# A change to a kernel

A Trainium2 kernel in raw Bass. Each change is traced through the code before it is run; then its result is given, and at the end why.

## The inputs

From the reference program:

~~~python
kernel_name = 'mk_adaln_d1_jaxref_r2_60d3a0'
~~~

The reference program's inputs, by name, type and shape:

~~~text
L0_attn_hidden_states: float32 [1, 8192, 512]
L0_attn_Wq: float32 [512, 512]
L0_attn_bq: float32 [512]
L0_attn_Wk: float32 [512, 512]
L0_attn_bk: float32 [512]
L0_attn_Wv: float32 [512, 512]
L0_attn_bv: float32 [512]
L0_attn_Wo: float32 [512, 512]
L0_attn_bo: float32 [512]
L0_ffn_Wv: float32 [512, 512]
L0_ffn_bv: float32 [512]
L0_ffn_Wg: float32 [8, 512]
L0_ffn_bg: float32 [8]
L0_ffn_Wp: float32 [8, 8, 512]
L0_ffn_alpha: float32 []
L0_ffn_g_r: float32 [8]
L0_ffn_b_r: float32 [8]
L0_ffn_g_c: float32 [8]
L0_ffn_b_c: float32 [8]
L0_ffn_W1: float32 [8, 32, 512]
L0_ffn_b1: float32 [8, 32]
L0_ffn_W2: float32 [8, 512, 32]
L0_ffn_b2: float32 [8, 512]
L0_c: float32 [1, 512]
L0_wmod: float32 [512, 3072]
~~~

## The kernel

This version passes the check below. Parts that the changes do not touch are left out, as marked.

~~~python
from contextlib import ExitStack
import concourse.bass as bass
from concourse import mybir
ALU = mybir.AluOpType
ACT = mybir.ActivationFunctionType
AX = mybir.AxisListType
F32 = mybir.dt.float32
F32R = mybir.dt.float32r
P = 128
D = 512
KB = D // P
HEADS = 16
DH = D // HEADS
# ... lines 14 to 18 left out
C = HID + PV + E
# ... lines 20 to 32 left out
def f32(ap):
    return ap.bitcast(F32)
# ... lines 35 to 55 left out
def build(nc, x, Wq, bq, Wk, bk, Wv, bv, Wo, bo, fWv, fbv, Wg, bg, Wp, alpha, g_r, b_r, g_c, b_c,
# ... lines 57 to 67 left out
    with ctx:
        def sb(name, shape, dt=F32, stack=ctx):
            return stack.enter_context(nc.sbuf_tensor(name, shape, dt))
        def sem(name):
            return ctx.enter_context(nc.semaphore(name))
        ps = ctx.enter_context(nc.psum_tensor("ps", [P, 8, D], F32))
        ident = sb("ident", [P, P])
# ... lines 75 to 77 left out
        half = sb("half", [P, 2 * E])
        raw_v = sb("raw_v", [P, KB, D])
        bo_ga = sb("bo_ga", [P, D])
        bvp_col = sb("bvp_col", [P, KB])
# ... lines 82 to 87 stand in the diff
        wvT = sb("wvT", [P, KB, D])
        woT = raw_v
        sb_col = sb("sb_col", [P, KB])
        cb1_col = sb("cb1_col", [P, KB])
        small = sb("small", [P, 2])
        qf = sb("qf", [P, 2, D])
        out_t = qf
        xin = sb("xin", [P, 2, D])
        stats = sb("stats", [P, 2, 6])
        mv = sb("mv", [P, 2, 2])
        veps = sb("veps", [P, 2])
        rstd = sb("rstd", [P, 2])
        xn = sb("xn", [P, 2, D])
# ... lines 101 to 108 stand in the diff
        v_lo = sb("v_lo", [P, KB, D], F32R)
        c_hi = sb("c_hi", [P, KB, C], F32R)
        c_lo = sb("c_lo", [P, KB, C], F32R)
        w2_hi = sb("w2_hi", [P, 2, D], F32R)
# ... lines 113 to 128 left out
        wtmp = sb("wtmp", [P, 2, D], F32, early)
        catT = sb("catT", [P, KB, CG * DH], F32, early)
        acc_c = sb("acc_c", [P, C], F32, early)
        wq_hi = sb("wq_hi", [P, KB, D], F32R, early)
        wq_lo = sb("wq_lo", [P, KB, D], F32R, early)
        wk_hi = sb("wk_hi", [P, KB, D], F32R, early)
        wk_lo = sb("wk_lo", [P, KB, D], F32R, early)
        bk_row = sb("bk_row", [P, D], F32, early)
        bq_row = sb("bq_row", [P, D], F32, early)
        xn_hi = sb("xn_hi", [P, 2, D], F32R, early)
        xn_lo = sb("xn_lo", [P, 2, D], F32R, early)
        zk = sb("zk", [P, 2, D], F32, early)
        xq = sb("xq", [P, 2, D], F32, early)
# ... lines 142 to 199 left out
        outer = x1[:, 5 * D:6 * D].rearrange("p (b n) -> p b n", n=P)
        late.close()
        c_in = sem("c_in")
# ... lines 203 to 214 stand in the diff
        v_in = sem("v_in")
        o_in = sem("o_in")
        fv_in = sem("fv_in")
# ... lines 218 to 223 left out
        pool_step = sem("pool_step")
        dve_const = sem("dve_const")
        dve_step = sem("dve_step")
# ... lines 227 to 232 stand in the diff
        mt_dve = sem("mt_dve")
        mt_act = sem("mt_act")
        kvm_done = sem("kvm_done")
# ... lines 236 to 239 left out
        prep_hi = sem("prep_hi")
        prep_taken = sem("prep_taken")
# ... lines 242 to 248 left out
        xn_done = sem("xn_done")
        xnh_done = sem("xnh_done")
        xnl_done = sem("xnl_done")
        xTb_done = sem("xTb_done")
        xTh_done = sem("xTh_done")
        xTl_done = sem("xTl_done")
# ... lines 255 to 332 left out
        bank_xT = ps[:, 4, :]
        bank_k, bank_q = ps[:, 6, :], ps[:, 7, :]
        bank_qaT, bank_x2T = ps[:, 4, :], ps[:, 5, :]
        def bank_y(h):
            return ps[:, h, :]
        def bank_o(h):
            return ps[:, 2 + 4 * h, :]
        def bank_f(h):
# ... lines 341 to 346 stand in the diff
        BANK["bq"] = 3
        IN_LOOP = len(JOBS)
        JOBS += ["ks", "kv", "g0", "g1", "g2", "g3"]
        BANK.update(zip(JOBS[IN_LOOP:], (5, 6, 0, 1, 2, 3)))
        JOB = {j: n for n, j in enumerate([j for j in JOBS if j[0] != "o" and j[:2] != "w2"])}
        SUMMED = {j: n for n, j in enumerate([j for step_jobs in PREP.values() for j in step_jobs
# ... lines 353 to 355 left out
        TAKE = {j: n for n, j in enumerate([j for j in JOBS if j not in SUMMED])}
        def bank(j):
            return ps[:, BANK[j], :]
        def bank_free(eng, j):
            before = [k for k in JOBS[:JOBS.index(j)] if BANK[k] == BANK[j]]
            if before and before[-1] in TAKE:
                eng.wait_ge(prep_taken, TAKE[before[-1]] + 1)
# ... lines 363 to 365 left out
                   + [j for j in JOBS if j[:2] in ("fv", "w2") or j[0] == "u"] + ["g0", "g1", "g2", "g3"])
        HI = {j: n for n, j in enumerate(HI_JOBS)}
        TMP_JOBS = [j for j in HI_JOBS if j[0] in "fw"]
# ... lines 369 to 375 stand in the diff
            return slice(DH * i, DH * (i + 1))
        def slab(raw, b):
            return raw.rearrange("p (g j f) -> p g j f", j=KB, f=DH)[:, :, b, :]
        def groups(row):
            return row.rearrange("p (g t) -> p g t", t=DH)
        def quarters(row):
# ... lines 382 to 387 stand in the diff
            sp.dma_start(c_col[:, 0, :], c.rearrange("a (p b) -> p (a b)", p=P)).then_inc(c_in, 16)
            sp.dma_start(xin[:, 0, :], xt[rows(0), :]).then_inc(x_in[0], 16)
            wm = wmod.rearrange("(p b) (v n) -> p b v n", p=P, n=D)
# ... lines 391 to 407 stand in the diff
                    v = MOD2_LOADS[i]
                    sp.wait_ge(prep_psum, JOB["sa"] + 1)
                    if v >= 2:
                        sp.wait_ge(mod2_done, KB * (v - 1))
                    sp.dma_start(wm_in[:, v % 2, :, :], wm[:, :, v + 2, :]).then_inc(wmv_in[v], 16)
                if i == T:
                    sp.wait_ge(xn_done, T)
# ... lines 415 to 420 left out
                if i == 3:
                    sp.wait_ge(rows_cleared, 2)
                    for n, src in enumerate((bv, fbv)):
                        for q in range(KB):
                            sp.dma_start(col_in[DH * q:DH * q + 1, n, :],
                                         src.rearrange("(a n) -> a n", a=1)[:, q * P:(q + 1) * P]).then_inc(rows_in, 16)
                    for row, src in ((bo_ga, bo), (fbv_row, fbv)):
                        row_load(row[:], src, rows_in)
                if i in (4, 5, 7, 8):
                    n = (4, 5, 7, 8).index(i)
                    cols = slice(n * P, (n + 1) * P)
                    sp.dma_start(raw_cat[quarter(n), 0:E, :], W1[:, :, cols].rearrange("e i f -> i e f")).then_inc(cat_in, 16)
                    sp.dma_start(raw_cat[quarter(n), E:E + PV // DH, :],
                                 Wp[:, :, cols].rearrange("(g e) q f -> (e q) g f", g=PV // DH)).then_inc(cat_in, 16)
                    sp.dma_start(raw_cat[DH * n:DH * n + E, CG - 1, :], Wg[:, cols]).then_inc(cat_in, 16)
# ... lines 436 to 438 left out
                if i in (14, 15):
                    sp.dma_start(raw_w2[:, i - 14, :],
                                 W2[4 * (i - 14):4 * (i - 13), :, :].rearrange("e (t g) i -> (e t) (g i)", t=DH)).then_inc(w2_in, 16)
                if i == 16:
                    sp.dma_start(bcat[:, 0:HID], b1.rearrange("(a e) i -> a (e i)", a=1).to_broadcast([P, HID])).then_inc(w2_in, 16)
# ... lines 444 to 446 left out
                    sp.dma_start(al[:, 0:1], alpha.to_broadcast([P, 1])).then_inc(w2_in, 16)
# ... lines 448 to 458 left out
            def bx_load(j):
                sp.dma_start(xin[:], xt[pair_rows(j), :].rearrange("(h p) d -> p h d", p=P)).then_inc(bx_in, 16)
            def q_load(j):
                wait_count(sp, q_back, 64 * j)
                for i in range(KB):
                    sp.dma_start(q_of(j)[DH * i:DH * (i + 1), :].rearrange("p (n f) -> p n f", f=P),
                                 q_dram[pair_rows(j), i * P:(i + 1) * P].rearrange("(n t) f -> t n f", t=DH)).then_inc(q_back, 16)
            def step(i, s):
                if live(i + 2, T) and not (isinstance(i, int) and i < 0):
                    sp.wait_ge(xn_done, i + 3)
                    sp.dma_start(xn_dram[rows(i + 2), :], xn[:, s, :]).then_inc(xn_out[s], 16)
                if live(i + 4, T):
                    wait_count(sp, xn_done, i + 3)
                    sp.dma_start(xin[:, s, :], xt[rows(i + 4), :]).then_inc(x_in[s], 16)
# ... lines 473 to 475 left out
                if live(i + 2, T) and not (isinstance(i, int) and i < 0):
                    sp.wait_ge(xn_out[s], bounced(i + 2, s))
                    sp.wait_ge(xTb_done, i + 1)
                    for c4 in range(KB):
                        sp.dma_start(xq[DH * c4:DH * (c4 + 1), s, :].rearrange("p (g f) -> p g f", f=P),
                                     xn_dram[rows(i + 2), c4 * P:(c4 + 1) * P].rearrange("(g t) f -> t g f", t=DH)).then_inc(xq_in[s], 16)
# ... lines 482 to 502 left out
        def _(pool):
            steps = [0]
            def link(ins):
                steps[0] += 1
                ins.then_inc(pool_step, 1)
                pool.wait_ge(pool_step, steps[0])
            link(nc.gpsimd.memset(ident[:], 0.0))
            nc.gpsimd.affine_select(out=ident[:], in_=ident[:], compare_op=ALU.not_equal, fill=1.0,
                                    base=0, pattern=[[-1, P]], channel_multiplier=1).then_inc(pool_const, 1)
            link(nc.gpsimd.memset(headmask[:], 1.0))
            hm = headmask[:].rearrange("p (g d) -> p g d", d=DH)
            link(nc.gpsimd.affine_select(out=hm, in_=hm, compare_op=ALU.is_ge, fill=0.0, base=0,
                                         pattern=[[-DH, P // DH], [0, DH]], channel_multiplier=1))
            nc.gpsimd.affine_select(out=hm, in_=hm, compare_op=ALU.is_ge, fill=0.0, base=DH - 1,
                                    pattern=[[DH, P // DH], [0, DH]], channel_multiplier=-1).then_inc(pool_const, 1)
            nc.gpsimd.memset(col_in[:], 0.0).then_inc(rows_cleared, 1)
            nc.gpsimd.memset(raw_cat[:, CG - 1, :], 0.0).then_inc(rows_cleared, 1)
# ... lines 520 to 528 stand in the diff
                                            ALU.pow).then_inc(rstd_done, 1)
                if live(i, T):
                    pool.wait_ge(kf_done, i + 1)
                    wait_count(pool, ks_done, i)
                    nc.gpsimd.tensor_tensor(ks_acc[:], ks_acc[:], kf[:, s, :], ALU.add).then_inc(ks_done, 1)
# ... lines 534 to 541 stand in the diff
                wait_count(pool, x1_done, 2 * j)
                nc.gpsimd.tensor_tensor(xb[:], xin[:], bo_ga[:].unsqueeze(1).to_broadcast([P, 2, D]),
                                        ALU.add).then_inc(xb_done, 1)
            pool.wait_ge(weights_ready, 1)
# ... lines 546 to 554 left out
            def q_times_ks(j):
                pool.wait_ge(q_back, 64 * (j + 1))
                wait_count(pool, den_done, j)
                nc.gpsimd.tensor_tensor(qks[:].rearrange("p h (g f) -> p (h g) f", f=P),
                                        q_of(j).rearrange("p (n f) -> p n f", f=P),
                                        ks_q[:].unsqueeze(1).to_broadcast([P, 2 * KB, P]),
# ... lines 561 to 566 left out
            def row_scale(j):
                pool.wait_ge(bveps_done, j + 1)
                wait_count(pool, x2_done, 2 * j)
                nc.gpsimd.tensor_tensor(rstd[:], veps[:], neg_half[:, 0:2], ALU.pow).then_inc(brstd_done, 1)
                pool.wait_ge(brstd_done, j + 1)
                nc.gpsimd.tensor_tensor(shift[:], neg_mean[:], rstd[:], ALU.mult).then_inc(shift_done, 1)
# ... lines 573 to 591 left out
        def _(act):
            act.wait_ge(c_in, 16)
            nc.scalar.activation(c_col[:, 1, :], c_col[:, 0, :], ACT.Exp, scale=-1.0).then_inc(c_exp, 1)
            def hi_scaled(j, dst, col):
                act.wait_ge(prep_psum, JOB[j] + 1)
                nc.scalar.activation(dst, bank(j)[:, 0:dst.shape[1]], ACT.Copy, scale=col).then_inc(prep_hi, 1)
            def hi_tmp(j, dst):
                act.wait_ge(prep_tmp, TMP[j] + 1)
                nc.scalar.copy(dst, wtmp[:, TMP[j] % 2, :]).then_inc(prep_hi, 1)
            def prepare(i, n):
                for j in prep_job(i, n):
                    b = int(j[-1]) if j[-1].isdigit() else 0
                    if j in ("ga", "gb"):
                        act.wait_ge(prep_psum, JOB[j] + 1)
                        nc.scalar.copy(wtmp[:, 1, :], bank(j)).then_inc(prep_taken, 1)
# ... lines 607 to 612 left out
                    elif j == "bc":
                        act.wait_ge(w2_in, 16 * SMALL_LOADS)
                        nc.scalar.activation(al[:, 1:2], al[:, 0:1], ACT.Exp, scale=-1.0).then_inc(al_exp, 1)
            def xT_high(i, s):
                act.wait_ge(xTb_done, i + 2)
                wait_count(act, xTl_done, i)
                wait_count(act, q_psum, i)
                nc.scalar.copy(xT_hi[:, 1 - s, :], bank_xT).then_inc(xTh_done, 1)
            def xn_high(i, s):
# ... lines 622 to 637 stand in the diff
                if live(i - 1, T):
                    act.wait_ge(zq_done, i)
                    wait_count(act, qf_done, i - 2)
                    nc.scalar.activation(exp_q[:, 1 - s, :], zq[:, 1 - s, :], ACT.Relu, scale=-1.0).then_inc(rq_done, 1)
                    act.wait_ge(rq_done, i)
                    nc.scalar.activation(exp_q[:, 1 - s, :], exp_q[:, 1 - s, :], ACT.Exp, scale=-1.0).then_inc(eq_done, 1)
                prepare(i, 0)
                if live(i, T):
                    act.wait_ge(zk_done, i + 1)
                    wait_count(act, kf_done, i - 1)
                    nc.scalar.activation(exp_k[:, s, :], zk[:, s, :], ACT.Relu, scale=-1.0).then_inc(rk_done, 1)
                    act.wait_ge(rk_done, i + 1)
                    nc.scalar.activation(exp_k[:, s, :], exp_k[:, s, :], ACT.Exp, scale=-1.0).then_inc(ek_done, 1)
# ... lines 651 to 655 left out
                    nc.scalar.copy(k_hi[:, s, :], kf[:, s, :]).then_inc(kh_done, 1)
# ... lines 657 to 663 left out
            for b in (2, 3):
                nc.scalar.activation(mt[b].rearrange("p (j i d) -> p i j d", i=KB, j=KB),
                                     ps[:, b, :].rearrange("p (i j d) -> p i j d", i=KB, j=KB), ACT.Copy,
                                     scale=ca4_col[:, b:b + 1]).then_inc(mt_act, 1)
            for b in range(KB):
                act.wait_ge(prep_psum, JOB[f"g{b}"] + 1)
                nc.scalar.copy(g_hi[:, b, :], bank(f"g{b}")).then_inc(prep_hi, 1)
            def x2T_high(j, h):
# ... lines 672 to 674 left out
                nc.scalar.copy(xT_hi[:, h, :], bank_x2T).then_inc(x2Th_done, 1)
            def qT_high(j, h):
# ... lines 677 to 680 left out
                nc.scalar.copy(qT_hi[:, h, :], qTf[:, h, :]).then_inc(qTh_done, 1)
            def den_plus_eps(j):
                act.wait_ge(den_done, j + 1)
                wait_count(act, zr_done, j)
                nc.scalar.activation(den_eps[:], den[:], ACT.Copy, bias=1e-6).then_inc(deneps_done, 1)
            def aT_high(j, h):
# ... lines 687 to 692 left out
                nc.scalar.copy(aT_hi[:, h, :], bank_qaT[:, 0:2 * P]).then_inc(aTh_done, 1)
            def functions(j):
                act.wait_ge(zf_done, 2 * j + 2)
                wait_count(act, c2_done, j)
                nc.scalar.activation(sq[:], zf[:, :, HID:HID + PV], ACT.Square, scale=PD ** -0.5).then_inc(sq_done, 1)
                wait_count(act, hz_done, j)
                nc.scalar.activation(th[:], zf[:, :, 0:HID], ACT.Tanh, scale=0.5).then_inc(th_done, 1)
# ... lines 700 to 703 left out
            def deviations(j, h):
# ... lines 705 to 707 left out
                nc.scalar.activation(neg_mean[:, h:h + 1], row_sum[:, h:h + 1], ACT.Copy,
                                     scale=-1.0 / D).then_inc(neg_mean_done, 1)
# ... lines 710 to 713 left out
            def variances_eps(j):
                act.wait_ge(sq_sum_done, 2 * j + 2)
                wait_count(act, brstd_done, j)
                nc.scalar.activation(veps[:], sq_sum[:], ACT.Copy, bias=EPS, scale=1.0 / D).then_inc(bveps_done, 1)
            def normalised(j, h):
                act.wait_ge(shift_done, j + 1)
                nc.scalar.activation(xn[:, h, :], x1_of(j, h), ACT.Identity, bias=shift[:, h:h + 1],
                                     scale=rstd[:, h:h + 1]).then_inc(x2_done, 1)
# ... lines 722 to 750 left out
        def _(dve):
            steps = [0]
            def link(ins):
                steps[0] += 1
                ins.then_inc(dve_step, 1)
                dve.wait_ge(dve_step, steps[0])
# ... lines 757 to 760 left out
            def statistics(i, s):
                dve.wait_ge(x_in[s], landed(i, s))
                nc.vector.bn_stats(stats[:, s, :], xin[:, s, :]).then_inc(stats_done, 1)
                dve.wait_ge(stats_done, i + 1)
            def mean_var(i, s):
                nc.vector.bn_aggr(mv[:, s, :], stats[:, s, :]).then_inc(mv_done, 1)
            def var_eps(i, s):
                dve.wait_ge(mv_done, i + 1)
                nc.vector.tensor_scalar(veps[:, s:s + 1], mv[:, s, 1:2], EPS, None, ALU.add).then_inc(veps_done, 1)
            def normed(i, s):
                dve.wait_ge(rstd_done, i + 1)
                if isinstance(i, int) and i <= 3:
                    wait_count(dve, xTb_done, i - 1)
                else:
# ... lines 775 to 781 stand in the diff
                dve.wait_ge(xTl_done, i)
                nc.vector.transpose(bank_xT.rearrange("p (j g t) -> p g j t", j=KB, g=KB),
                                    xq[:, s, :].rearrange("p (g j f) -> p g j f", g=KB, j=KB)).then_inc(xTb_done, 1)
            def xT_low(i, s):
                dve.wait_ge(xTh_done, i + 1)
                wait_count(dve, q_psum, i - 1)
                nc.vector.tensor_tensor(xT_lo[:, s, :], bank_xT, f32(xT_hi[:, s, :]), ALU.subtract).then_inc(xTl_done, 1)
# ... lines 789 to 792 left out
            link(nc.vector.tensor_scalar(c_col[:, 2, :], c_col[:, 1, :], 1.0, None, ALU.add))
            link(nc.vector.reciprocal(c_col[:, 1, :], c_col[:, 2, :]))
            nc.vector.tensor_tensor(c_col[:, 2, :], c_col[:, 0, :], c_col[:, 1, :], ALU.mult).then_inc(silu_done, 1)
            def full(j):
                dve.wait_ge(prep_psum, JOB[j] + 1)
            def taken_by(ins, j):
                ins.then_inc(prep_taken, 1)
                dve.wait_ge(prep_taken, TAKE[j] + 1)
            accs = [0]
            def accumulate(acc, src, col, first):
                if accs[0]:
                    dve.wait_ge(acc_step, accs[0])
                if first:
                    ins = nc.vector.tensor_scalar(acc, src, col, None, ALU.mult)
                else:
                    ins = nc.vector.scalar_tensor_tensor(out=acc, in0=src, scalar=col, in1=acc, op0=ALU.mult, op1=ALU.add)
                ins.then_inc(acc_step, 1)
                accs[0] += 1
            normed(0, 0)
            def low(j, src, col, hi, lo):
# ... lines 813 to 843 stand in the diff
                dve.wait_ge(wmv_in[v], 16)
                if b == 0:
                    ins = nc.vector.tensor_scalar(mod2[:, v, :], wm_in[:, v % 2, b, :], c_col[:, 2, b:b + 1], None, ALU.mult)
                else:
                    dve.wait_ge(mod2_done, KB * v + b)
                    ins = nc.vector.scalar_tensor_tensor(out=mod2[:, v, :], in0=wm_in[:, v % 2, b, :],
                                                         scalar=c_col[:, 2, b:b + 1], in1=mod2[:, v, :],
                                                         op0=ALU.mult, op1=ALU.add)
                ins.then_inc(mod2_done, 1)
            def gate(j, v):
                dve.wait_ge(prep_taken, TAKE[j] + 1)
                g, sign = wtmp[:, 1, :], wtmp[:, 0, :]
                link(nc.vector.tensor_scalar(sign, g, 0.0, 2.0, ALU.is_ge, ALU.mult))
                link(nc.vector.tensor_scalar(sign, sign, 1.0, None, ALU.subtract))
                link(nc.vector.tensor_tensor(g, g, sign, ALU.mult))
                link(nc.vector.scalar_tensor_tensor(out=mod2[:, v, :], in0=g, scalar=0.25,
                                                    in1=sign, op0=ALU.max, op1=ALU.mult))
            def scaled(i):
                for j in prep_job(i, 1):
                    if j in TMP:
# ... lines 864 to 866 left out
                        else:
                            bank_free(dve, j)
                            dve.wait_ge(w2_in, 16 * SMALL_LOADS)
                            nc.vector.transpose(bank(j).rearrange("p (t g) -> p g t", t=DH),
                                                groups(raw_w2[:, int(j[-1]), :])).then_inc(w_turned, 1)
# ... lines 872 to 874 left out
            def tmp_low(j, lo, hi):
                dve.wait_ge(prep_tmp, TMP[j] + 1)
                dve.wait_ge(prep_hi, HI[j] + 1)
                return nc.vector.tensor_tensor(lo, wtmp[:, TMP[j] % 2, :], f32(hi), ALU.subtract)
            LOGITS = slice(HID + PV, C)
            def prepare(i, n):
                for j in prep_job(i, n):
# ... lines 882 to 890 left out
                    if j[:3] == "cat":
                        dve.wait_ge(cat_in, 16 * 3 * KB)
                        nc.vector.transpose(groups(catT[:, b, :]),
                                            raw_cat[:].rearrange("p g (j f) -> p g j f", f=DH)[:, :, b, :]).then_inc(w_turned, 1)
# ... lines 895 to 897 left out
                        nc.vector.tensor_scalar(catT[:, b, LOGITS], catT[:, b, LOGITS], small[:, 1:2], None,
                                                ALU.subtract).then_inc(cat_done, 1)
# ... lines 900 to 907 left out
                    if j[0] == "o":
                        bank_free(dve, j)
                        dve.wait_ge(o_in, 16 * KB)
                        nc.vector.transpose(groups(bank(j)), slab(raw_o[:], b)).then_inc(w_turned, 1)
# ... lines 912 to 922 left out
                    elif j == "sb":
                        nc.vector.tensor_copy(sb_col[:], bank(j)[:, 0:KB])
                        taken_by(nc.vector.tensor_scalar(cb1_col[:], bank(j)[:, KB:2 * KB], 1.0, None, ALU.add), j)
                    elif j[:2] == "fv":
                        tmp_low(j, v_lo[:, b, :], v_hi[:, b, :])
                        accumulate(acc_fv[:], bank(j), sb_col[:, b:b + 1], b == 0)
                    elif j[0] == "u":
                        low(j, bank(j)[:, 0:C], cb1_col[:, b:b + 1], c_hi[:, b, :], c_lo[:, b, :])
                        accumulate(acc_c[:], bank(j)[:, 0:C], sb_col[:, b:b + 1], False)
                    elif j == "bc":
                        dve.wait_ge(w2_in, 16 * SMALL_LOADS)
                        link(nc.vector.memset(bcat[:, HID:HID + PV], 0.0))
                        link(nc.vector.tensor_reduce(small[:, 0:1], bcat[:, LOGITS], AX.X, ALU.add))
                        link(nc.vector.tensor_scalar(small[:, 1:2], small[:, 0:1], 1.0 / E, None, ALU.mult))
                        link(nc.vector.tensor_scalar(bcat[:, LOGITS], bcat[:, LOGITS], small[:, 1:2], None, ALU.subtract))
                        taken_by(nc.vector.tensor_tensor(bf_row[:], bank(j)[:, 0:C], bcat[:], ALU.add), j)
                    elif j == "bfv":
                        taken_by(nc.vector.tensor_tensor(b2raw[:], bank(j), b2raw[:], ALU.add), j)
                        link(nc.vector.tensor_tensor(b2raw[:], b2raw[:], gb, ALU.mult))
                        for h in range(2):
                            hi, lo = slice(64 * h, 64 * h + 2 * E), slice(64 * h + 32, 64 * h + 32 + E)
# ... lines 944 to 949 stand in the diff
            def b2_and_value_bias():
                dve.wait_ge(w2_in, 16 * SMALL_LOADS)
                dve.wait_ge(mod2_done, 4 * KB)
                nc.vector.memset(f32(b2st[:]), 0.0)
                link(nc.vector.tensor_tensor(b2raw[:], b2raw[:], fbv_row[:], ALU.add))
            def router_constants():
                dve.wait_ge(al_exp, 1)
                link(nc.vector.tensor_scalar(al[:, 2:3], al[:, 1:2], 1.0, None, ALU.add))
                link(nc.vector.reciprocal(al[:, 3:4], al[:, 2:3]))
                link(nc.vector.tensor_scalar(rt[:, 2, :], rt[:, 2, :], al[:, 3:4], None, ALU.mult))
                link(nc.vector.scalar_tensor_tensor(out=rt[:, 4, :], in0=rt[:, 3, :], scalar=al[:, 3:4], in1=rt[:, 0, :],
                                                    op0=ALU.mult, op1=ALU.add))
                nc.vector.tensor_copy(small[:, 0:1], bf_row[:, 0:1]).then_inc(weights_ready, 1)
            def step(i, s):
                if live(i - 1, T):
                    dve.wait_ge(q_psum, i)
                    wait_count(dve, q_out[1 - s], landed(i - 1, 1 - s) - 16)
                    nc.vector.tensor_tensor(zq[:, 1 - s, :], bank_q, bq_row[:], ALU.add).then_inc(zq_done, 1)
# ... lines 968 to 973 left out
                if live(i - 1, T):
                    dve.wait_ge(eq_done, i)
                    nc.vector.scalar_tensor_tensor(out=qf[:, 1 - s, :], in0=zq[:, 1 - s, :], scalar=0.0,
                                                   in1=exp_q[:, 1 - s, :], op0=ALU.max, op1=ALU.add).then_inc(qf_done, 1)
                if live(i, T):
# ... lines 979 to 981 left out
                    nc.vector.tensor_tensor(zk[:, s, :], bank_k, bk_row[:], ALU.add).then_inc(zk_done, 1)
                if early_turn:
                    for b in range(KB):
                        low_q(b)
                    xT_low(i + 1, 1 - s)
                prepare(i, 0)
                if ahead:
                    normed(i + 2, s)
                if live(i + 1, T) and not early_turn:
                    turned_x(i + 1, 1 - s)
                if live(i, T):
                    dve.wait_ge(ek_done, i + 1)
                    nc.vector.scalar_tensor_tensor(out=kf[:, s, :], in0=zk[:, s, :], scalar=0.0,
                                                   in1=exp_k[:, s, :], op0=ALU.max, op1=ALU.add).then_inc(kf_done, 1)
                    scaled(i)
                    if live(i + 1, T) and not early_turn:
                        xT_low(i + 1, 1 - s)
                    dve.wait_ge(kf_done, i + 1)
                    dve.wait_ge(kh_done, i + 1)
                    wait_count(dve, m_done, i - 1)
                    nc.vector.tensor_tensor(k_lo[:, s, :], kf[:, s, :], f32(k_hi[:, s, :]), ALU.subtract).then_inc(kl_done, 1)
# ... lines 1003 to 1008 stand in the diff
                    b2_and_value_bias()
                if isinstance(i, int) and i == PREP_STEPS - 1:
                    router_constants()
# ... lines 1012 to 1015 left out
            for b in (0, 1):
                nc.vector.tensor_scalar(mt[b].rearrange("p (j i d) -> p i j d", i=KB, j=KB),
                                        ps[:, b, :].rearrange("p (i j d) -> p i j d", i=KB, j=KB),
                                        ca4_col[:, b:b + 1], None, ALU.mult).then_inc(mt_dve, 1)
            full("ks")
            nc.vector.tensor_copy(ks_row[:], bank("ks")).then_inc(ks_row_done, 1)
            for i in range(KB):
                quad = slice(DH * i, DH * (i + 1))
                nc.vector.tensor_copy(ks_q[quad, :], bank("ks")[quad, i * P:(i + 1) * P]).then_inc(ksq_done, 1)
            dve.wait_ge(ks_row_done, 1)
            heads = headmask[:].rearrange("p (i d) -> p i d", d=DH)
            for b in range(KB):
                last = nc.vector.scalar_tensor_tensor(out=outer[:, b, :].rearrange("p (i d) -> p i d", d=DH),
# ... lines 1029 to 1034 left out
            def denominators(j):
                dve.wait_ge(qks_done, j + 1)
                wait_count(dve, deneps_done, j)
                nc.vector.tensor_reduce(den[:].rearrange("p h n -> p (h n)"), qks[:].rearrange("p h (n d) -> p (h n) d", d=DH),
                                        AX.X, ALU.add).then_inc(den_done, 1)
# ... lines 1040 to 1044 left out
            for b in (0, 2):
# ... lines 1046 to 1049 left out
                ins = nc.vector.tensor_tensor(kvm[:, pair, :], kvm[:, pair, :], outer[:, pair, :], ALU.add)
                ins.then_inc(kvm_done, 1)
            dve.wait_ge(kvm_done, 2)
            nc.vector.tensor_copy(small[:, 0:1], kvm[:, 0, 0:1]).then_inc(prep_taken, 1)
            denominators(0)
            dve.wait_ge(b_cleared, 3)
            for b in range(KB):
                j = f"g{b}"
                dve.wait_ge(prep_hi, HI[j] + 1)
                nc.vector.tensor_tensor(g_lo[:, b, :], bank(j), f32(g_hi[:, b, :]), ALU.subtract).then_inc(prep_taken, 1)
# ... lines 1060 to 1075 left out
            def x2T_low(j, h):
                t = 2 * j + h
                dve.wait_ge(x2Th_done, t + 1)
                nc.vector.tensor_tensor(xT_lo[:, h, :], bank_x2T, f32(xT_hi[:, h, :]), ALU.subtract).then_inc(x2Tl_done, 1)
            def qT_low(j, h):
                t = 2 * j + h
                dve.wait_ge(qTh_done, t + 1)
                nc.vector.tensor_tensor(qT_lo[:, h, :], qTf[:, h, :], f32(qT_hi[:, h, :]), ALU.subtract).then_inc(qTl_done, 1)
# ... lines 1084 to 1088 left out
            def aT_low(j, h):
                t = 2 * j + h
                dve.wait_ge(aTh_done, t + 1)
                nc.vector.tensor_tensor(aT_lo[:, h, :], bank_qaT[:, 0:2 * P], f32(aT_hi[:, h, :]),
                                        ALU.subtract).then_inc(aTl_done, 1)
            def biased(j, h):
# ... lines 1095 to 1097 left out
                nc.vector.tensor_tensor(zf[:, h, 0:C], bank_f(h), bf_row[:], ALU.add).then_inc(zf_done, 1)
            def probes(j):
                dve.wait_ge(sq_done, j + 1)
                wait_count(dve, cn_done, j)
                nc.vector.tensor_reduce(c2[:].rearrange("p h e -> p (h e)"), sq[:].rearrange("p h (e q) -> p (h e) q", q=PD),
                                        AX.X, ALU.add).then_inc(c2_done, 1)
            def finished(j, h):
# ... lines 1105 to 1109 left out
                nc.vector.tensor_tensor(out_t[:, h, :], bank_y(h),
                                        x1_of(j, h), ALU.add).then_inc(fin_done, 1)
# ... lines 1112 to 1130 left out
            def scores(j):
# ... lines 1132 to 1138 left out
                nc.vector.tensor_tensor(sx[:, :, 0:E], s3[:], bias_row.unsqueeze(1).to_broadcast([P, 2, E]),
                                        ALU.add).then_inc(sx_done, 1)
# ... lines 1141 to 1145 left out
                nc.vector.tensor_tensor(sm[:], sx[:, :, 0:E], over(m8[:, :, 0], [P, 2, E]), ALU.subtract).then_inc(sm_done, 1)
# ... lines 1147 to 1149 left out
            def weights(j):
# ... lines 1151 to 1155 left out
                nc.vector.tensor_reduce(wsum[:], wn[:], AX.X, ALU.add).then_inc(wsum_done, 1)
# ... lines 1157 to 1164 left out
                nc.vector.tensor_copy(ws_pair[:, :, :, 0:E].bitcast(F32R),
                                      wt[:].unsqueeze(2).to_broadcast([P, 2, 2, E])).then_inc(wth_done, 1)
# ... lines 1167 to 1171 left out
                nc.vector.tensor_tensor(ws_pair[:, :, 0, E:2 * E], wt[:], ws_pair[:, :, 0, 0:E],
                                        ALU.subtract).then_inc(aw_done, 1)
# ... lines 1174 to 1214 left out
        def _(pe):
            pe.wait_ge(dve_const, 1)
            pe.wait_ge(pool_const, 1)
            def three(dst, parts, start, stop, low_ready=None, n_low=0):
# ... lines 1219 to 1223 left out
                for n, (ah, al_, bh, bl) in enumerate(parts):
                    last = nc.tensor.matmul(dst, al_, bh, start=False, stop=stop and n == len(parts) - 1)
                return last
            def transposes(j, raw, fb):
                bank_free(pe, j)
                for n in range(KB):
                    last = nc.tensor.transpose(natural(bank(j))[:, :, n, :], raw[:, n, fb * P:(fb + 1) * P], ident[:])
                last.then_inc(prep_psum, 1)
            def sum_rows(j, acc):
                bank_free(pe, j)
                nc.tensor.matmul(bank(j)[:, 0:acc.shape[1]], ones[:], acc, start=True, stop=True).then_inc(prep_psum, 1)
            def warm_up(bank, n):
                for _ in range(n):
                    nc.tensor.matmul(ps[:, bank, 0:P], ones[:], ones[:], start=True, stop=True)
            warm_up(5, WARM_UP)
            def columns(j, col, parts):
                for b in range(KB):
                    for n, (part, pick) in enumerate(parts):
                        last = nc.tensor.matmul(bank(j)[:, col + b:col + b + 1], part[:, b * P:(b + 1) * P], pick,
                                                start=(n == 0), stop=(n == len(parts) - 1))
# ... lines 1244 to 1269 stand in the diff
            SUMS = {"ga": 0, "gb": 3}
            def prepare(i, n):
                for j in prep_job(i, n):
# ... lines 1273 to 1275 left out
                    if j == "bq":
                        pe.wait_ge(q_turned, KB)
                        bias_rows(j, q_turn)
# ... lines 1279 to 1293 left out
                    elif j[0] == "u":
                        pe.wait_ge(cat_done, KB)
                        bank_free(pe, j)
                        for d in range(KB):
                            last = nc.tensor.matmul(bank(j)[:, 0:C], raw_fv[:, d, b * P:(b + 1) * P], catT[:, d, 0:C],
                                                    start=(d == 0), stop=(d == KB - 1))
                        last.then_inc(prep_psum, 1)
# ... lines 1301 to 1306 left out
            def step(i, s):
                if live(i, T):
                    if isinstance(i, int) and i == 0:
                        pe.wait_ge(wlo_done, KB)
                    pe.wait_ge(xTh_done, i + 1)
                    wait_count(pe, zk_done, i)
                    three(bank_k, [(xT_hi[:, s, b * P:(b + 1) * P], xT_lo[:, s, b * P:(b + 1) * P],
# ... lines 1314 to 1319 stand in the diff
                    p = 1 - s
                    first = isinstance(i, int) and i == 1
# ... lines 1322 to 1327 stand in the diff
                        blk = slice(b * P, (b + 1) * P)
                        last = three(ps[:, b, :], [(xn_hi[:, p, blk], xn_lo[:, p, blk], k_hi[:, p, :], k_lo[:, p, :])],
                                     first, final)
                    last.then_inc(m_done, 1)
                prepare(i, 1)
                if live(i, T):
                    if isinstance(i, int) and i == 0:
                        pe.wait_ge(wlo_done, 2 * KB)
                    wait_count(pe, zq_done, i)
                    three(bank_q, [(xT_hi[:, s, b * P:(b + 1) * P], xT_lo[:, s, b * P:(b + 1) * P],
                                    wq_hi[:, b, :], wq_lo[:, b, :]) for b in range(KB)], True, True).then_inc(q_psum, 1)
# ... lines 1339 to 1342 left out
            for b in range(KB):
                blk = slice(b * P, (b + 1) * P)
                for f, ready, n in ((0, mt_dve, 1), (2, mt_act, 1), (1, mt_dve, 2), (3, mt_act, 2)):
                    pe.wait_ge(ready, n)
                    last = nc.tensor.matmul(bank("kv")[:, blk], wvT[:, f, blk], mt[f][:, blk], start=(f == 0), stop=(f == KB - 1))
            last.then_inc(prep_psum, 1)
            for b in range(KB):
                pe.wait_ge(kvm_done, b // 2 + 1)
                nc.tensor.matmul(bank(f"g{b}"), kvm[:, b, :], woT[:, b, :], start=True, stop=True).then_inc(prep_psum, 1)
# ... lines 1352 to 1378 left out
            def turn(dst, src, n):
                for b in range(n):
                    blk = slice(b * P, (b + 1) * P)
                    last = nc.tensor.transpose(dst[:, blk], src[:, blk], ident[:])
                return last
            def turn_hidden(j, h):
# ... lines 1385 to 1389 left out
                turn(bank_qaT, aw[:, h, :], 2).then_inc(aT_psum, 1)
            def turn_x2(j, h):
# ... lines 1392 to 1394 left out
                turn(bank_x2T, xn[:, h, :], KB).then_inc(x2T_psum, 1)
            def step_b(j):
                if isinstance(j, int) and j == 0:
                    pe.wait_ge(prep_taken, len(TAKE))
# ... lines 1399 to 1454 left out
~~~

## The check

Each version is built for the chip and then run in the instruction-level simulator with its race detector on. The run must end, and the outputs must be finite and agree with the reference within bounds. A version can fail by a data race, a semaphore race, a deadlock, NaN or inf, wrong values, a read of memory that it has not written, or a refusal by the build. The simulator fills memory that was never written with NaN and refuses most reads of bytes that still belong to an earlier tile.

## Change 1, to the kernel above

~~~diff
--- before.py
+++ after.py
@@ -82,6 +82,8 @@
         rt = sb("rt", [P, 5, E])
         al = sb("al", [P, 4])
         mod_turn = sb("mod_turn", [P, 2, P])
+        mod_turn4 = sb("mod_turn4", [P, 2, P])
+        ca1_col = sb("ca1_col", [P, KB])
         ca4_col = sb("ca4_col", [P, KB])
         ks_acc = sb("ks_acc", [P, D])
         c_col = sb("c_col", [P, 3, KB])
@@ -101,8 +103,8 @@
         xT_hi = sb("xT_hi", [P, 2, D], F32R)
         xT_lo = sb("xT_lo", [P, 2, D], F32R)
         first = ExitStack()
-        raw_k = sb("raw_k", [P, KB * D], F32, first)
-        raw_q = sb("raw_q", [P, KB * D], F32, first)
+        raw_k = sb("raw_k", [P, KB, D], F32, first)
+        raw_q = sb("raw_q", [P, KB, D], F32, first)
         wm_in = sb("wm_in", [P, 2, KB, D], F32, first)
         first.close()
         v_hi = sb("v_hi", [P, KB, D], F32R)
@@ -203,12 +205,15 @@
         wk_in = sem("wk_in")
         wq_in = sem("wq_in")
         silu_done = sem("silu_done")
+        k_psum_turned = sem("k_psum_turned")
+        q_psum_turned = sem("q_psum_turned")
         k_turned = sem("k_turned")
         q_turned = sem("q_turned")
         o_turned = sem("o_turned")
         bias_turned = sem("bias_turned")
         w_turned = sem("w_turned")
-        xp_done = sem("xp_done")
+        ca_done = sem("ca_done")
+        rows_kept = sem("rows_kept")
         wma_in = [sem(f"wma_in{b}") for b in range(KB)]
         wmv_in = [sem(f"wmv_in{v}") for v in range(4)]
         bias_in = sem("bias_in")
@@ -227,6 +232,7 @@
         c_exp = sem("c_exp")
         al_exp = sem("al_exp")
         mod2_done = sem("mod2_done")
+        mod4_turned = sem("mod4_turned")
         acc_step = sem("acc_step")
         wlo_done = sem("wlo_done")
         cat_done = sem("cat_done")
@@ -341,6 +347,7 @@
             return ps[:, 3 + 4 * h, 0:C]
         JOBS = ["sa", "bk"]
         BANK = {"sa": 0, "bk": 2}
+        K_BANK, Q_BANK = (5, 6, 7, 2), (3, 5, 7, 4)
         for step_jobs in PREP.values():
             JOBS += [j for j in step_jobs if j and j[0] != "v" and j[:3] != "cat"]
             BANK.update({j: 5 for j in step_jobs if j})
@@ -369,7 +376,8 @@
         TMP = {j: n for n, j in enumerate(TMP_JOBS)}
         k_turn = [exp_k[:, 0, :], exp_k[:, 1, :], zk[:, 0, :], zk[:, 1, :]]
         q_turn = [exp_q[:, 0, :], exp_q[:, 1, :], zq[:, 0, :], zq[:, 1, :]]
-        sa4_col = mod_turn[:, 0, :].rearrange("p (j t) -> p j t", t=DH)[:, :, 0]
+        sa1_col = mod_turn[:, 0, :].rearrange("p (j t) -> p j t", t=DH)[:, :, 0]
+        sa4_col = mod_turn4[:, 0, :].rearrange("p (j t) -> p j t", t=DH)[:, :, 0]
         fbv_col = col_turn[:, 1, :].rearrange("p (j t) -> p j t", t=DH)[:, :, 0]
         bv_col = col_turn[:, 0, :].rearrange("p (j t) -> p j t", t=DH)[:, :, 0]
         def quarter(i):
@@ -382,6 +390,10 @@
             return row.rearrange("p (j i d) -> p i j d", i=KB, j=KB)
         def natural(row):
             return row.rearrange("p (i j d) -> p i j d", i=KB, j=KB)
+        def moved(row, t):
+            return quarters(row) if t < 2 else row
+        def kept(row, t):
+            return natural(row) if t < 2 else row
         block = ctx.enter_context(nc.Block())
         @block.sync
         def _(sp):
@@ -391,17 +403,14 @@
             def quarter_load(raw, src, i, signal):
                 sp.dma_start(raw[quarter(i), :].rearrange("p (g f) -> p g f", f=P),
                              src[:, i * P:(i + 1) * P].rearrange("(g t) f -> t g f", t=DH)).then_inc(signal, 16)
-            def turned_load(raw, src, signal):
-                for i in range(KB):
-                    quarter_load(raw, src, i, signal)
             def row_load(row, src, signal):
                 sp.dma_start(row, src.rearrange("(a n) -> a n", a=1).to_broadcast([P, row.shape[1]])).then_inc(signal, 16)
-            turned_load(raw_k, Wk, wk_in)
+            sp.dma_start(raw_k[:], Wk.rearrange("(r p) f -> p r f", p=P)).then_inc(wk_in, 16)
             for b in range(KB):
                 sp.dma_start(wm_in[:, :, b, :], wm[:, b, 0:2, :]).then_inc(wma_in[b], 16)
+            sp.dma_start(raw_q[:], Wq.rearrange("(r p) f -> p r f", p=P)).then_inc(wq_in, 16)
             sp.dma_start(xin[:, 1, :], xt[rows(1), :]).then_inc(x_in[1], 16)
             row_load(bk_row[:], bk, bias_in)
-            turned_load(raw_q, Wq, wq_in)
             row_load(bq_row[:], bq, bias_in)
             def loads(i):
                 if i in MOD2_LOADS:
@@ -520,9 +529,6 @@
             link(nc.gpsimd.memset(ks_acc[:], 0.0))
             pool.wait_ge(dve_const, 1)
             def step(i, s):
-                if -1 <= i <= 0:
-                    pool.wait_ge(xn_done, i + 2)
-                    nc.gpsimd.tensor_copy(quarters(xq[:, 1 - s, :]), natural(xn[:, 1 - s, :])).then_inc(xp_done, 1)
                 if live(i + 2, T):
                     wait_count(pool, veps_done, i + 3)
                     nc.gpsimd.tensor_tensor(rstd[:, s:s + 1], veps[:, s:s + 1], neg_half[:, 0:1],
@@ -534,8 +540,8 @@
                 if live(i + 1, T):
                     pool.wait_ge(xnh_done, i + 2)
                     pool.wait_ge(xn_done, i + 2)
-                    nc.gpsimd.tensor_tensor(quarters(xn_lo[:, 1 - s, :]), natural(xn[:, 1 - s, :]),
-                                            quarters(f32(xn_hi[:, 1 - s, :])), ALU.subtract).then_inc(xnl_done, 1)
+                    nc.gpsimd.tensor_tensor(moved(xn_lo[:, 1 - s, :], i + 1), kept(xn[:, 1 - s, :], i + 1),
+                                            moved(f32(xn_hi[:, 1 - s, :]), i + 1), ALU.subtract).then_inc(xnl_done, 1)
             sweep_tiles(step, -2, T - 1)
             def biased_x(j):
                 pool.wait_ge(bx_in, 16 * (j + 1))
@@ -622,16 +628,25 @@
                 act.wait_ge(xn_done, i + 1)
                 wait_count(act, m_done, i - 1)
                 wait_count(act, xnl_done, i - 1)
-                nc.scalar.copy(quarters(xn_hi[:, s, :]), natural(xn[:, s, :])).then_inc(xnh_done, 1)
+                nc.scalar.copy(moved(xn_hi[:, s, :], i), kept(xn[:, s, :], i)).then_inc(xnh_done, 1)
+            def evacuate(banks, turn, b, raw_turned, done):
+                act.wait_ge(raw_turned, b + 1)
+                nc.scalar.copy(turn[b], ps[:, banks[b], :]).then_inc(done, 1)
             xT_high(-1, 1)
+            for b in range(KB):
+                evacuate(K_BANK, k_turn, b, k_psum_turned, k_turned)
             xn_high(0, 0)
-            act.wait_ge(prep_taken, TAKE["sa"] + 1)
+            act.wait_ge(ca_done, 1)
             for b in range(KB):
                 act.wait_ge(k_turned, b + 1)
-                nc.scalar.activation(wk_hi[:, b, :], k_turn[b], ACT.Copy, scale=ca4_col[:, b:b + 1]).then_inc(prep_hi, 1)
+                nc.scalar.activation(wk_hi[:, b, :], k_turn[b], ACT.Copy, scale=ca1_col[:, b:b + 1]).then_inc(prep_hi, 1)
+            for b in range(KB):
+                evacuate(Q_BANK, q_turn, b, q_psum_turned, q_turned)
             for b in range(KB):
                 act.wait_ge(q_turned, b + 1)
-                nc.scalar.activation(wq_hi[:, b, :], q_turn[b], ACT.Copy, scale=ca4_col[:, b:b + 1]).then_inc(prep_hi, 1)
+                nc.scalar.activation(wq_hi[:, b, :], q_turn[b], ACT.Copy, scale=ca1_col[:, b:b + 1]).then_inc(prep_hi, 1)
+            for n in range(2):
+                nc.scalar.copy(wtmp[:, n, :], ps[:, n, :]).then_inc(rows_kept, 1)
             def step(i, s):
                 if i == 0:
                     xT_high(i, s)
@@ -775,7 +790,8 @@
                     dve.wait_ge(xn_out[s], bounced(i - 2, s))
                 wait_count(dve, xnh_done, i - 1)
                 wait_count(dve, xnl_done, i - 1)
-                nc.vector.tensor_scalar(xn[:, s, :], xin[:, s, :], mv[:, s, 0:1], rstd[:, s:s + 1],
+                dst, src = (xn[:, s, :], xin[:, s, :]) if i < 2 else (quarters(xn[:, s, :]), natural(xin[:, s, :]))
+                nc.vector.tensor_scalar(dst, src, mv[:, s, 0:1], rstd[:, s:s + 1],
                                         ALU.subtract, ALU.mult).then_inc(xn_done, 1)
             def turned_x(i, s):
                 dve.wait_ge(xq_in[s], regrouped(i, s))
@@ -813,31 +829,30 @@
                 dve.wait_ge(prep_hi, HI[j] + 1)
                 return nc.vector.scalar_tensor_tensor(out=lo, in0=src, scalar=col, in1=f32(hi),
                                                       op0=ALU.mult, op1=ALU.subtract)
-            dve.wait_ge(wk_in, 16 * KB)
+            xT_low(0, 0)
+            full("sa")
+            for n in (1, 0):
+                for i in range(KB):
+                    last = nc.vector.transpose(groups(mod_turn[quarter(i), n, :]),
+                                               natural(ps[quarter(i), n, :])[:, :, i, :])
+                    last.then_inc(bias_turned, 1)
+                if n == 1:
+                    dve.wait_ge(bias_turned, KB)
+                    nc.vector.tensor_scalar(ca1_col[:], groups(mod_turn[:, 1, :])[:, :, 0], 1.0, None,
+                                            ALU.add).then_inc(ca_done, 1)
+            dve.wait_ge(bias_turned, 2 * KB)
+            taken_by(nc.vector.tensor_copy(small[:, 0:1], mod_turn[:, 0, 0:1]), "sa")
             for b in range(KB):
-                nc.vector.transpose(groups(k_turn[b]), slab(raw_k[:], b)).then_inc(k_turned, 1)
-            xT_low(0, 0)
+                low(f"k{b}", k_turn[b], ca1_col[:, b:b + 1], wk_hi[:, b, :], wk_lo[:, b, :]).then_inc(wlo_done, 1)
             statistics(1, 1)
             mean_var(1, 1)
             var_eps(1, 1)
-            full("sa")
-            for n in (1, 0):
-                for i in range(KB):
-                    nc.vector.transpose(mod_turn[quarter(i), n, :],
-                                        ps[quarter(i), n, i * P:(i + 1) * P]).then_inc(bias_turned, 1)
-            dve.wait_ge(bias_turned, 2 * KB)
-            taken_by(nc.vector.tensor_scalar(ca4_col[:], groups(mod_turn[:, 1, :])[:, :, 0], 1.0, None, ALU.add), "sa")
-            for b in range(KB):
-                low(f"k{b}", k_turn[b], ca4_col[:, b:b + 1], wk_hi[:, b, :], wk_lo[:, b, :]).then_inc(wlo_done, 1)
-            normed(1, 1)
             dve.wait_ge(bias_in, 32)
             full("bk")
             taken_by(nc.vector.tensor_tensor(bk_row[:], bank("bk"), bk_row[:], ALU.add), "bk")
-            dve.wait_ge(wq_in, 16 * KB)
-            for b in range(KB):
-                nc.vector.transpose(groups(q_turn[b]), slab(raw_q[:], b)).then_inc(q_turned, 1)
+            normed(1, 1)
             def low_q(b):
-                low(f"q{b}", q_turn[b], ca4_col[:, b:b + 1], wq_hi[:, b, :], wq_lo[:, b, :]).then_inc(wlo_done, 1)
+                low(f"q{b}", q_turn[b], ca1_col[:, b:b + 1], wq_hi[:, b, :], wq_lo[:, b, :]).then_inc(wlo_done, 1)
             GA, SB, CB, GB = range(4)
             ga, gb = mod2[:, GA, :], mod2[:, GB, :]
             def modulation(v, b):
@@ -944,6 +959,14 @@
                             nc.vector.tensor_copy(b2st[hi, h, :], b2raw[hi, :])
                             link(nc.vector.tensor_copy(b2st[lo, h, :], b2raw[lo, :]))
                             link(nc.vector.tensor_tensor(b2st[lo, h, :], b2raw[lo, :], f32(b2st[lo, h, :]), ALU.subtract))
+            def mod_columns(n):
+                dve.wait_ge(rows_kept, 2)
+                for i in range(KB):
+                    nc.vector.transpose(mod_turn4[quarter(i), n, :],
+                                        wtmp[quarter(i), n, i * P:(i + 1) * P]).then_inc(mod4_turned, 1)
+                dve.wait_ge(mod4_turned, KB * (2 - n))
+                if n == 1:
+                    link(nc.vector.tensor_scalar(ca4_col[:], groups(mod_turn4[:, 1, :])[:, :, 0], 1.0, None, ALU.add))
             def bias_columns():
                 dve.wait_ge(rows_in, 160)
                 link(nc.vector.transpose(col_turn[:].rearrange("p n f -> p (n f)"), col_in[:].rearrange("p n f -> p (n f)")))
@@ -1003,6 +1026,8 @@
                 if 1 <= i <= 4 * KB:
                     modulation((i - 1) // KB, (i - 1) % KB)
                 prepare(i, 1)
+                if i in (6, 9):
+                    mod_columns(1 if i == 6 else 0)
                 if i == 15:
                     bias_columns()
                 if i == 24:
@@ -1244,26 +1269,37 @@
                 return last
             all_rows = ones[:, 0:1]
             def turn_x(t, s):
-                pe.wait_ge(xp_done, t + 1)
+                pe.wait_ge(xn_done, t + 1)
                 wait_count(pe, xTl_done, t)
                 for b in range(KB):
-                    last = nc.tensor.transpose(bank_xT[:, b * P:(b + 1) * P], xq[:, s, b * P:(b + 1) * P], ident[:])
+                    last = nc.tensor.transpose(bank_xT[:, b * P:(b + 1) * P], xn[:, s, b * P:(b + 1) * P], ident[:])
                 last.then_inc(xTb_done, 1)
+            def turn_weight(raw, b, bank_of, done):
+                for n in range(KB):
+                    last = nc.tensor.transpose(ps[:, bank_of[b], n * P:(n + 1) * P], raw[:, n, b * P:(b + 1) * P], ident[:])
+                last.then_inc(done, 1)
             def bias_rows(j, turn):
                 bank_free(pe, j)
                 for b in range(KB):
-                    last = nc.tensor.matmul(bank(j), sa4_col[:, b:b + 1].to_broadcast([P, P]), turn[b],
+                    last = nc.tensor.matmul(bank(j), sa1_col[:, b:b + 1].to_broadcast([P, P]), turn[b],
                                             start=(b == 0), stop=(b == KB - 1))
                 last.then_inc(prep_psum, 1)
+            turn_x(0, 0)
+            pe.wait_ge(wk_in, 16)
+            for b in range(KB):
+                turn_weight(raw_k, b, K_BANK, k_psum_turned)
             pe.wait_ge(silu_done, 1)
             for b in range(KB):
                 pe.wait_ge(wma_in[b], 16)
                 for v in range(2):
                     last = nc.tensor.matmul(ps[:, v, :], c_col[:, 2, b:b + 1].to_broadcast([P, P]), wm_in[:, v, b, :],
                                             start=(b == 0), stop=(b == KB - 1))
-                if b == 0:
-                    turn_x(0, 0)
             last.then_inc(prep_psum, 1)
+            pe.wait_ge(wq_in, 16)
+            pe.wait_ge(k_turned, KB - 1)
+            pe.wait_ge(xTl_done, 1)
+            for b in range(KB):
+                turn_weight(raw_q, b, Q_BANK, q_psum_turned)
             pe.wait_ge(prep_taken, TAKE["sa"] + 1)
             pe.wait_ge(k_turned, KB)
             bias_rows("bk", k_turn)
@@ -1314,6 +1350,7 @@
                                     wk_hi[:, b, :], wk_lo[:, b, :]) for b in range(KB)], True, True,
                           xTl_done, i + 1).then_inc(k_psum, 1)
                 if i == 0:
+                    pe.wait_ge(q_turned, KB)
                     turn_x(1, 1)
                 prepare(i, 0)
                 if live(i - 1, T):
@@ -1322,6 +1359,7 @@
                     final = isinstance(i, int) and i == T
                     if first:
                         pe.wait_ge(prep_taken, TAKE["bq"] + 1)
+                        pe.wait_ge(rows_kept, 2)
                     pe.wait_ge(xnl_done, i)
                     pe.wait_ge(kl_done, i)
                     for b in range(KB):
~~~

### Trace

1. Hunks in order.
- Allocations: `mod_turn4` (1,024 B per partition) and `ca1_col` (16 B) are new; `raw_k`, `raw_q` become `[P, KB, D]` with the same bytes.
- Semaphores: `k_psum_turned`, `q_psum_turned`, `ca_done`, `rows_kept`, `mod4_turned` are new; `xp_done` goes.
- `K_BANK = (5, 6, 7, 2)`, `Q_BANK = (3, 5, 7, 4)`; `sa1_col` views `mod_turn`, `sa4_col` views `mod_turn4`; `moved`, `kept`.
- SP: one DMA each for Wk and Wq, +16 each, in a new order.
- Pool: the copy into `xq` goes; `xn_lo` picks its layout by tile.
- ACT: evacuates the turned weights, scales by `ca1_col`, saves banks 0 and 1 into `wtmp`.
- DVE: `normed` permutes from tile 2; the modulation turn is reordered; `mod_columns` runs at steps 6 and 9.
- PE: `turn_x` reads `xn`; `turn_weight` for K and Q; extra waits in steps 0 and 1.

2. Weight layout. `raw_k[p, r, f]` is Wk[128r+p, f]. `turn_weight` transposes `raw[:, n, b*P:(b+1)*P]` into columns `n*P`. So `k_turn[b][p, o]` = Wk[o, 128b+p]: the feature on partition p of block b is 128b+p. The other contraction operand and the scales must use the same order.

3. Scale columns. The source `natural(ps[quarter(i), n, :])[:, :, i, :]` has offsets 128g+32i+t. Each 32×32 turn puts row 0's value at partition 32i+t, group g, column 0. `sa1_col[p, g]` and `ca1_col[p, g]` are therefore feature 128g+p. The two sides agree.

4. Tiles 0 and 1. `xn` is natural and PE transposes `xn[:, s, b*P:(b+1)*P]`, giving feature 128b+p. `xn_hi` uses `quarters`/`natural` as before, so M keeps feature 128i+32b+d on partition 32i+d.

5. Tiles from 2. `normed` stores position 128j+32i+d = feature 128i+32j+d. The bounce puts stored column 128c+f of token 32g+t at `xq[32c+t, 128g+f]`. The DVE transpose sends stored column 128c+32j+f to partition 32c+f, block j. Stored 128c+32j+f holds feature 128j+32c+f, which is 128j+p. This agrees with step 2. `xn_hi`, copied straight, already holds `quarters` order, so M agrees with tiles 0 and 1, and the `ca4_col` scaling after the loop still needs the old order.

6. Could the old-order columns be wrong? `mod_columns` transposes `wtmp[quarter(i), n, i*P:(i+1)*P]`, giving feature 128i+32j+t at column j: the old formula. The DVE waits for 4 at n=1 (step 6) and 8 at n=0 (step 9), matching `KB * (2 - n)`. Values are right if `wtmp` still holds the rows.

7. PSUM, K. Warm-up and the K turn both write bank 5 from PE, whose matmuls complete in order. ACT reads bank `K_BANK[b]` after `k_psum_turned >= b+1`. PE writes 5, 6, 7, 2; xT is in 4, sa in 0 and 1. No overlap.

8. PSUM, Q. Banks 5 and 7 are reused after `pe.wait_ge(k_turned, KB - 1)`: three evacuations cover 5, 6, 7. Bank 4 is reused after `xTl_done >= 1`; DVE's `xT_low(0, 0)` waited for ACT's `xTh_done`, so both readers are done. Bank 2 is rewritten by `bk` only after `k_turned >= 4`. Bank 6 for tile 0 follows `wlo_done >= 4`, itself after the evacuations. Bank 4 for `turn_x(1, 1)` follows `q_turned >= KB`, which also frees bank 5 before `prepare(0, 0)`. Bank 3 for `bq` has the same wait, and bank 7 for `bank_q` waits `wlo_done >= 8`. All closed.

9. PSUM banks 0 and 1. ACT copies them after `wq_hi`; `ca_done` orders it after the n=1 turns, not explicitly after the n=0 turns in bank 0. Could two reads collide there? The Trainium skill's PSUM page counts ACT and DVE reads of one bank and quadrant in one cycle as a collision. After `ca_done` DVE has four 128-element turns left. ACT has four 512-column scalings, four evacuations and four more scalings, each above 500 ns, before its copy. The bytes are only read, so no data race by order; a real overlap is remote in time but rests on timing. PE overwrites these banks at step 1 after `rows_kept >= 2`, and DVE's n=0 reads precede `prep_taken` for `sa`.

10. Deadlock walk. PE `turn_x(0,0)` needs `xn_done` 1; DVE issues `normed(0, 0)` first. ACT `xT_high(-1, 1)` takes `xTb_done` 1, DVE `xT_low` follows. PE turns K, ACT evacuates; PE does sa with `silu_done` already given earlier on DVE. DVE gives `ca_done`; ACT writes `wk_hi`; PE turns Q needing only earlier events. DVE gives `prep_taken`, does four `low`, then tile 1 statistics and `bk`; PE's `bk` needs `k_turned` 4 and `sa`, both met. `normed(1, 1)` needs Pool's second pow, from `veps_done` 2, issued before it. PE step 0 then finds `wlo_done` 4, `q_turned` 4, `xn_done` 2. ACT step 0 takes `xTb_done` 2. No cycle.

11. Data ordering. DVE's `low` reads ACT-written `k_turn` after `prep_hi`, and ACT itself waited for `k_turned`. PE's `sa1_col` read follows `prep_taken` for sa, issued after `bias_turned >= 8`. `low` reads `ca1_col` after `prep_hi`, which follows `ca_done`. PE's new read of `xn` slot 0 must finish before `normed(2, 0)`: `wait_count(dve, xTb_done, i - 1)` asks for 1 at i=2 and 2 at i=3. Closed. The `xq` slots now see their first write from SP, before DVE's `xq_in` wait.

12. Overlays. The `first` region is 8+8+16 KiB, reused by `v_hi` and later tensors. Printed writes of `v_lo` and `c_lo` follow later PE jobs, issued after the weight turns, and PE reads are done by `q_turned`. The rest of the overlay's users are left out. Growth is about 1,040 B and the total cannot be formed.

13. Lifetime of `wtmp`. ACT's copy of `ga` writes `wtmp[:, 1, :]`, `gate` writes both halves, and the TMP jobs write both. `ga` needs `mod2` slice 0, complete only at step 4; a `w2` job needs data loaded at steps 14 and 15; `fv` accumulates with `sb_col`, from a slice complete at step 8. Whether `ga` comes before step 9 is in `PREP`, left out. The reader of `sa4_col` is likewise left out, and `mod4_turned` is awaited by DVE alone, so that reader has to be ordered behind DVE's wait in step 9. These stay open but nothing printed breaks them.

14. Legality. PE transposes fp32 SBUF into fp32 PSUM with the loaded identity; ACT reads PSUM and writes SBUF; the DVE turn has 32-partition blocks at aligned quarters. `i < 2` is a plain comparison; the loop index already met `-1 <= i <= 0` without a guard in Pool's step.

15. Weighing. Layouts and bank reuse close on printed lines. The riskiest new access is the Q turn into bank 4, closed by `pe.wait_ge(xTl_done, 1)`. Remaining doubt is the `wtmp` lifetime up to step 9, a possible race or wrong value, then the read pair on bank 0. The forecast is a pass.

Verdict before the run: it passes the check (chance of passing: 70 in 100).

### Result

The version failed with a data race.

~~~text
PsumBankConflict: PSUM bank conflict (core 0): Activation READ(ps) and the earlier DVE READ(ps) both use PSUM bank 0, partitions 0-31, and nothing orders them: the earlier instruction is DVE instruction #18 and engine Activation is only synchronized with DVE instructions through #17.
Prior Instruction I-5481 : DVE StreamTranspose out=[dt.float32@mod_turn_set:[[256, 32], [1, 128]]] in=[dt.float32@ps_set:[[4096, 32], [128, 4], [1, 32]]]  update:S[bias_turned]++1
Current Instruction I-2377 : ACT TensorCopy out=[dt.float32@wtmp_set:[[1024, 128], [1, 512]]] in=[dt.float32@ps_set:[[4096, 128], [1, 512]]]  update:S[rows_kept]++1
~~~

## Trying a fix

Step 9 found this read pair. DVE #18 is the `i = 0`, `n = 0` turn of bank 0, partitions 0-31; ACT's `ca_done` wait reaches only #17. ACT's `wtmp` copy must wait for the `sa` count of `prep_taken`, given after `bias_turned >= 2 * KB`.

~~~diff
--- before.py
+++ after.py
@@ -646,4 +646,5 @@
                 act.wait_ge(q_turned, b + 1)
                 nc.scalar.activation(wq_hi[:, b, :], q_turn[b], ACT.Copy, scale=ca1_col[:, b:b + 1]).then_inc(prep_hi, 1)
+            act.wait_ge(prep_taken, TAKE["sa"] + 1)
             for n in range(2):
                 nc.scalar.copy(wtmp[:, n, :], ps[:, n, :]).then_inc(rows_kept, 1)
~~~

The count comes after all eight DVE turns of banks 0 and 1, so both ACT copies are ordered behind them. DVE gives it before it waits for any `wk_hi`, so no cycle arises, and the later `bk` increment follows the counted one. No space is added. The remaining risk is a second fault that the first one hid, above all the `wtmp` lifetime up to step 9 and the left-out reader of `sa4_col`. Chance of passing: 76 in 100.

The patched version gave wrong values.

~~~text
output 0 (1, 8192, 512): relative error 1.793e+00 (under 2e-2 is asked for); farthest at (0, 493, 493): -0.9695906639099121 for 6.928243160247803
~~~

### A second try, on top of the first

The bank 0 fault is gone and another, which it hid, now shows. The message gives a relative error of 1.793e+00 against 2e-2. The rows saved in `wtmp` are likely overwritten before `mod_columns` reads them: slot 1 at step 6, slot 0 at step 9. `modulation(0, 3)` completes the `ga` slice at step 4. ACT then copies its sum into `wtmp[:, 1, :]`, and `gate` writes `sign` into `wtmp[:, 0, :]`. A gate before step 9 leaves gate values in `sa4_col`; an ordered overwrite raises no race. Its step is in left-out `PREP`. The line `if i in (6, 9):` sets it off. Both turns must precede the gate; steps 1 and 2 suffice, since `rows_kept` is already 2 before ACT's step 0.

~~~diff
--- before.py
+++ after.py
@@ -1028,6 +1028,6 @@
                     modulation((i - 1) // KB, (i - 1) % KB)
                 prepare(i, 1)
-                if i in (6, 9):
-                    mod_columns(1 if i == 6 else 0)
+                if i in (1, 2):
+                    mod_columns(1 if i == 1 else 0)
                 if i == 15:
                     bias_columns()
~~~

Both slots are turned before `ga` can be complete, and `mod4_turned` still reaches 4 and then 8 in the same order. ACT gives `rows_kept` before its first step, so the DVE wait cannot close a cycle. No space is added. Any reader of `sa4_col` comes at least as safely after the write. The doubt is that `PREP` is left out, so the wrong values may have another source. Chance of passing: 66 in 100.

The patched version passed the check.

The run confirms both patches together, on the simulator and not on a chip. The wait orders ACT's copies behind the DVE turns; the earlier `mod_columns` steps cure the wrong values. Which write spoilt the rows is a guess at left-out `PREP`. "Both turns must precede the gate" is too weak for slot 1, which must be read before ACT's `ga` copy.

## Why change 1 failed

The rule that decides the race is on the Trainium skill's PSUM page: two engines may not access one bank and quadrant at once, reads included. Before the change ACT waited on `prep_taken` for "sa", and no printed ACT copy read the modulation rows in banks 0 and 1.

The second rule: a saved copy must be read before its buffer is written again. An overwrite that is itself ordered before the read raises no race and leaves only wrong values. Before the change `ca4_col` and `sa4_col` came straight from `mod_turn`, with no copy in `wtmp` to outlive other writes. The run with the wait alone and the passing run differ only in the steps of `mod_columns`, so the late reads brought the wrong values; that the `ga` job's writes were the ones in between is likely, since its step is left out.

On a chip an actual overlap would raise `PSUM_COLLISION` and corrupt reads. Here eight scalings and four evacuations stand between `ca_done` and the copy, against four short turns, so an overlap looks unlikely; not run.

The trace in hindsight. Step 9 reached the very pair and let it pass. It noted that `ca_done` does not order ACT after the n=0 turns, then wrote "The bytes are only read, so no data race by order" and let estimated durations stand in for a wait. The skill page it cited counts ACT and DVE reads as a collision, and the check asks for order, not distance in time. Step 15 then said bank reuse closes on printed lines, contrary to step 9, and ranked the read pair behind the `wtmp` question of step 13.

That question proved to be the second fault: moving the reads in `mod_columns` earlier turned wrong values into a pass. Step 13 had the printed bound in hand, `mod2` slice 0 complete at step 4, against reads at steps 6 and 9. With `PREP` left out it could not close the lifetime, and it should have weighed more against the forecast than "nothing printed breaks them". The patched version reads both slots before that bound.

To carry over. When a change adds a PSUM access, or replaces a wait on the end of a PSUM reader's sequence by one on its middle, check that every other engine's access to the same bank and quadrant, reads included, is ordered against it by a semaphore; durations are not an order. When it parks data in a shared buffer, check that the last read is ordered before the next write there by any other job; a race detector says nothing of an ordered overwrite.
